# A change to a kernel

A Trainium2 kernel in raw Bass. Each change is traced through the code before it is run; then its result is given, and at the end why.

## The inputs

The reference program's inputs, by name, type and shape:

~~~text
x: float32 [2048, 256]
adj: int32 [2048, 2048]
L0_gnn_x2: float32 [2048, 256]
L0_gnn_v: float32 [2048, 256]
L1_gnn_in_W: float32 [256, 256]
L1_gnn_in_b: float32 [256]
L1_gnn_out_W: float32 [256, 256]
L1_gnn_out_b: float32 [256]
L1_gnn_r_W: float32 [256, 768]
L1_gnn_r_b: float32 [256]
L1_gnn_z_W: float32 [256, 768]
L1_gnn_z_b: float32 [256]
L1_gnn_h_W: float32 [256, 768]
L1_gnn_h_b: float32 [256]
L1_gnn_o1_W: float32 [256, 256]
L1_gnn_o1_b: float32 [256]
L1_gnn_o2_W: float32 [256, 256]
L1_gnn_o2_b: float32 [256]
L2_gnn_W_self: float32 [256, 256]
L2_gnn_b_self: float32 [256]
L2_gnn_W_nb: float32 [256, 256]
L2_gnn_b_nb: float32 [256]
L2_gnn_W_comb: float32 [512, 256]
L2_gnn_b_comb: float32 [256]
L3_gnn_WQ: float32 [256, 256]
L3_gnn_WK: float32 [256, 256]
L3_gnn_WV: float32 [256, 256]
L3_gnn_we: float32 [1, 32]
L3_gnn_be: float32 [1]
~~~

## The kernel

This version passes the check below. Parts that the changes do not touch are left out, as marked.

~~~python
from contextlib import ExitStack
import concourse.bass as bass
from concourse import mybir
ALU = mybir.AluOpType
ACT = mybir.ActivationFunctionType
F32 = mybir.dt.float32
F16 = mybir.dt.float16
BF16 = mybir.dt.bfloat16
I32 = mybir.dt.int32
AX_X = mybir.AxisListType.X
P = 128
N = 2048
D = 256
H = 8
HD = D // H
NT = N // P
DC = D // P
CW = 512
NC = N // CW
STEPS = 5
GATES = 3
EPS = 1e-5
BIG = 2.0 ** 100
STATE_SCALE = 1024.0
def split_halves(nc, eng, hi, lo, src, scale, hi_done):
    nc.vector.tensor_scalar(hi, src, scale, None, ALU.mult).then_inc(hi_done[0], 1)
    hi_done[1] += 1
    eng.wait_ge(hi_done[0], hi_done[1])
    return nc.vector.scalar_tensor_tensor(lo, src, scale, hi, ALU.mult, ALU.subtract)
HG = P // HD
def stack_head(queue, h, stack, hi, lo, order, done):
    fc, r = divmod(h, HG)
    for g, half in enumerate(order):
        queue.dma_start(stack[g * HD:(g + 1) * HD, h, :],
                        (hi, lo)[half][r * HD:(r + 1) * HD, fc, :]).then_inc(done, 16)
    return 16 * len(order)
Q_ORDER = (0, 0, 1, 1)
K_ORDER = (0, 1, 0, 1)
def masked_attention(nc, name, qs, ks, vs, X, adj_in, adj, hard, scale, out_scale, score_bias,
                     hot=None, stacks=(), x_rows=None):
    adj_tiles = adj.rearrange("(t p) n -> t p n", p=P)
    PAIRS = NT // 2
    UNITS = 2 * H
    LAST = PAIRS - 1
    TW = 1024 if hard else 512
    TC = N // TW
    SC = 2
    SW = N // SC
    NB = 4
    CREDIT = 2 * SC * H
    BANKS = [0, 1] if hard else [0, 1, 2, 0, 1, 2, 0, 2]
    EARLY = 2 if hard else 3
    OB = 2 if hard else 1
    low = -2.0 ** 60 if hard else -BIG
    PT = F16 if hard else F32
    with ExitStack() as ctx:
        def sb(n, shape, dt):
            return ctx.enter_context(nc.sbuf_tensor(name + n, shape, dt))
        def sem(n):
            return ctx.enter_context(nc.semaphore(name + n))
        mask = sb("mask", [P, 2, N], F32)
        S = sb("S", [P, NB, N], F32)
        pt_hi = sb("pt_hi", [P, 2, N], F16)
        pt_lo = None if hard else sb("pt_lo", [P, 2, N], F16)
        mn = sb("mn", [P, NB, SC], F32)
        sums = sb("sums", [P, 2, H], F32)
# ... lines 67 to 72 stand in the diff
        ps_O = ctx.enter_context(nc.psum_tensor(name + "psO", [P, OB, H, 2 * HD], F32))
        adj_landed = [sem(f"adj_landed{b}") for b in range(2)]
        adj_used = sem("adj_used")
        scores_ready = sem("scores_ready")
        masked = sem("masked")
# ... lines 78 to 84 stand in the diff
        o_used = sem("o_used")
        ident_ready = sem("ident_ready")
        unbiased = sem("unbiased") if hard else None
        first_mask = sem("first_mask")
        stack_landed = [sem(f"stack_landed{h}") for h in range(1, H)] if stacks else []
        x_landed = sem("x_landed")
        passed_dve = sem("passed_dve")
        passed_pool = sem("passed_pool")
        tail = sem("tail")
        block = ctx.enter_context(nc.Block())
        def spot(i, j):
            return UNITS * i + j, j, j % H, 2 * i + j // H
        def bank(b, c):
# ... lines 98 to 103 stand in the diff
            prologue()
            slot(0, 0)
            slot(0, 1)
            with eng.Fori(0, LAST) as i:
                for j in range(2, UNITS + 2):
                    slot(i, j)
            for j in range(2, UNITS + 2):
                slot(LAST, j)
        def previous(i, j, n):
            return not isinstance(i, int) or 0 <= UNITS * i + j - n < UNITS * PAIRS
        @block.sync
        def _(sp):
            if stacks:
                for h in range(1, H):
                    for stack in stacks:
                        stack_head(sp, h, *stack, stack_landed[h - 1])
            if x_rows is not None:
                for landed in stack_landed:
                    sp.wait_ge(landed, 16 * 4 * len(stacks))
                sp.dma_start(X[:], x_rows).then_inc(x_landed, 16)
            with sp.Fori(1, PAIRS) as i:
                for b in range(2):
                    sp.wait_ge(adj_used, 2 * i + b - 1)
                    sp.dma_start(adj_in[:, b, :],
                                 adj_tiles[bass.ds(2 * i + b, 1)].rearrange("o p n -> (o p) n")
                                 ).then_inc(adj_landed[b], 16)
        @block.gpsimd
        def _(pool):
            pool.memset(ident[:], 0.0).then_inc(ident_ready, 1)
# ... lines 133 to 159 stand in the diff
                u, b, h, q = spot(i, j)
                if stacks and 0 < j < H and chunks[0] == 0 and (not isinstance(i, int) or i == 0):
                    pe.wait_ge(stack_landed[h - 1], 16 * 4 * len(stacks))
                for c in chunks:
                    pe.wait_ge(masked, CREDIT - SC + SC * u + c + 1)
                    for k in range(SW // CW):
                        col = c * SW + k * CW
                        last = nc.tensor.matmul(ps_S[:, c, k * CW:(k + 1) * CW],
                                                qs[:, h, bass.ds(q * P, P)] if not isinstance(q, int)
                                                else qs[:, h, q * P:(q + 1) * P],
                                                ks[:, h, col:col + CW], start=True, stop=True)
                    last.then_inc(scores_ready, 1)
            def flip(i, j, c):
                u, b, h, q = spot(i, j)
# ... lines 174 to 183 stand in the diff
                last.then_inc(transposed, 1)
            def weigh(i, j):
                u, b, h, q = spot(i, j)
                if hard:
# ... lines 188 to 194 stand in the diff
                for t in range(NT):
                    for half in halves:
                        last = nc.tensor.matmul(ps_O[:, (j // H) % OB, h, :], half[:, b % 2, t * P:(t + 1) * P],
                                                vs[:, t, h, :], start=(t == 0 and half is pt_hi),
                                                stop=(t == NT - 1 and half is halves[-1]))
                last.then_inc(pv_done, 1)
            def slot(i, j):
                if valid(i, j):
                    for c in range(EARLY):
                        flip(i, j, c)
                if valid(i, j + 2):
                    scores(i, j + 2, [1])
                if previous(i, j, 1):
                    weigh(i, j - 1)
                if valid(i, j):
                    for c in range(EARLY, TC):
                        flip(i, j, c)
                if valid(i, j + 3):
                    scores(i, j + 3, [0])
            def prologue():
                pe.sem_inc(transposed, NB * TC)
                pe.sem_inc(pv_done, 2)
                pe.wait_ge(ident_ready, 2)
                for j in range(2):
                    scores(0, j, [0, 1])
                scores(0, 2, [0])
            run(pe, prologue, slot)
        @block.scalar
        def _(act):
            def exponent(i, j):
                u, b, h, q = spot(i, j)
                at = b % NB
                act.wait_ge(masked, CREDIT + SC * (u + 1))
                if hard:
                    act.wait_ge(transposed, TC * (u + 1))
                    nc.scalar.activation(hot[:, at, :], S[:, at, :], ACT.Exp, bias=mn[:, at, 1:2],
                                         scale=-1.0).then_inc(probs_ready, 1)
                else:
                    nc.scalar.activation(S[:, at, :], S[:, at, :], ACT.Exp, bias=mn[:, at, 1:2], scale=-1.0,
                                         accum_out=sums[:, (j // H) % 2, h:h + 1]).then_inc(probs_ready, 1)
            def high(i, j, c):
                u, b, h, q = spot(i, j)
                act.wait_ge(transposed, NB * TC + TC * u + c + 1)
                if c == 0:
# ... lines 239 to 244 stand in the diff
                nc.scalar.activation(o_low[:, (j // H) % 2, :, :], ps_O[:, (j // H) % OB, :, HD:2 * HD], ACT.Copy
                                     ).then_inc(olow_ready, 1)
            def slot(i, j):
# ... lines 248 to 253 stand in the diff
                    high(i, j, 0 if hard else TC - 1)
                if previous(i, j, 1) and (j - 1) % H == H - 1:
                    low_out(i, j - 1)
            def prologue():
# ... lines 258 to 263 stand in the diff
        def _(dve):
            def mask_chunk(i, j, c):
                u, b, h, q = spot(i, j)
                if h == 0 and c == 0:
                    dve.wait_ge(adj_used, q + 1)
                if c == 0:
                    if hard:
                        dve.wait_ge(probs_ready, u + 1)
                    else:
                        dve.wait_ge(transposed, TC * (u + 1))
                if c:
                    dve.wait_ge(masked, CREDIT + SC * u + c)
                dve.wait_ge(scores_ready, SC * u + c + 1)
                dve.sem_inc(passed_dve, 1)
                cols = slice(c * SW, (c + 1) * SW)
                nc.vector.tensor_tensor_reduce(S[:, b % NB, cols], ps_S[:, c, :], mask[:, (j // H) % 2, cols], -scale,
                                               mn[:, b % NB, 0:1] if c else -scale * low / 2 if hard else 3.0e38,
                                               ALU.add, ALU.min, accum_out=mn[:, b % NB, c:c + 1]).then_inc(masked, 1)
            def take_half(i, j):
                u, b, h, q = spot(i, j)
                dve.wait_ge(transposed, NB * TC + TC * (u + 1))
                dve.wait_ge(pv_done, u + 1)
                nc.vector.tensor_copy(pt_hi[:, b % 2, TW:2 * TW], ps_T[:, bank(b, 1)[0], :]).then_inc(half_read[1], 1)
            def low_half(i, j, c):
                u, b, h, q = spot(i, j)
                cols = slice(c * TW, (c + 1) * TW)
                dve.wait_ge(hi_ready, TC * u + c + 1)
                nc.vector.tensor_tensor(pt_lo[:, b % 2, cols], ps_T[:, bank(b, c)[0], :], pt_hi[:, b % 2, cols],
                                        ALU.subtract).then_inc(banks_used, 1)
            def add_halves(i, j):
                u, b, h, q = spot(i, j)
                at = (j // H) % 2
                dve.wait_ge(olow_ready, q + 1)
                nc.vector.tensor_tensor(o_sum[:, at], ps_O[:, (j // H) % OB, :, 0:HD], o_low[:, at], ALU.add
                                        ).then_inc(o_used, 1)
                if not hard:
                    nc.vector.reciprocal(rinv[:, at, :], sums[:, at, :]).then_inc(tail, 1)
            def normalise(i, j):
                u, b, h, q = spot(i, j)
                at = (j // H) % 2
                dve.wait_ge(tail, 2 * q + 1)
                dve.wait_ge(o_used, OB + q + 1)
                nc.vector.tensor_tensor(o_sum[:, at], o_sum[:, at],
                                        rinv[:, at, :].rearrange("p (h o) -> p h o", o=1).broadcast_to([P, H, HD]),
                                        ALU.mult).then_inc(tail, 1)
            def add_to_x(i, j):
                u, b, h, q = spot(i, j)
                at = (j // H) % 2
                if hard:
                    dve.wait_ge(o_used, OB + q + 1)
                else:
                    dve.wait_ge(tail, 2 * q + 2)
                if x_rows is not None:
                    dve.wait_ge(x_landed, 16)
                xq = X[:, q, :] if isinstance(q, int) else X[:, bass.ds(q, 1), :].rearrange("p o d -> p (o d)")
                nc.vector.scalar_tensor_tensor(xq, o_sum[:, at].rearrange("p h d -> p (h d)"), out_scale, xq,
                                               ALU.mult, ALU.add)
            def slot(i, j):
                ending = previous(i, j, 2) and (j - 2) % H == H - 1
                if valid(i, j + 2):
                    mask_chunk(i, j + 2, 0)
# ... lines 325 to 331 stand in the diff
                if ending and not hard:
                    normalise(i, j - 2)
                if valid(i, j + 2):
                    mask_chunk(i, j + 2, 1)
                if not hard and valid(i, j):
                    low_half(i, j, 2)
                    low_half(i, j, 3)
                if ending:
                    add_to_x(i, j - 2)
            def prologue():
                dve.sem_inc(masked, CREDIT)
# ... lines 343 to 349 stand in the diff
                    first.then_inc(unbiased, 1)
                    dve.wait_ge(unbiased, 1)
                    first = nc.vector.tensor_scalar(mask[:, 0, :], mask[:, 0, :], score_bias, None, ALU.add)
                first.then_inc(first_mask, 1)
                dve.wait_ge(first_mask, 1)
                for j in range(2):
                    for c in range(SC):
                        mask_chunk(0, j, c)
            run(dve, prologue, slot)
def layer_norm(nc, name, X, ident=None, XT=None, halves=None, saved=None, beside=None, update=None):
    SAVES = 4
    PART = NT // SAVES
    with ExitStack() as ctx:
        def sb(n, shape, dt):
            return ctx.enter_context(nc.sbuf_tensor(name + n, shape, dt))
        def sem(n):
            return ctx.enter_context(nc.semaphore(name + n))
        stats = sb("stats", [P, NT, 6], F32)
        mean_var = sb("mean_var", [P, NT, 2], F32)
        eps = sb("eps", [P, 1], F32)
        std = sb("std", [P, NT], F32)
        rstd = sb("rstd", [P, NT], F32)
        if update is not None:
            jobs, func, bias, YT = update
            ps_y = ctx.enter_context(nc.psum_tensor(name + "ps_y", [P, 4, CW], F32))
            ps_back = ctx.enter_context(nc.psum_tensor(name + "ps_back", [P, 2, 2, D], F32))
            y_made = sem("y_made")
            y_ready = sem("y_ready")
            y_back = sem("y_back")
            x_updated = sem("x_updated")
        stats_done = sem("stats_done")
        moments_done = sem("moments_done")
        std_done = sem("std_done")
        rstd_done = sem("rstd_done")
        eps_done = sem("eps_done")
        normed = sem("normed")
        if XT is not None:
            ps = ctx.enter_context(nc.psum_tensor(name + "ps", [P, 2, CW], F32))
            flipped = sem("flipped")
            read = sem("read")
            hi_done = sem("hi_done")
        if saved is not None:
            written = sem("written")
        block = ctx.enter_context(nc.Block())
        groups = [(fc, c) for c in range(NC) for fc in range(DC)]
        @block.sync
        def _(sp):
            if beside is not None:
                beside.load(sp)
            if saved is not None:
                for k in range(SAVES):
                    tiles = slice(k * PART, (k + 1) * PART)
                    sp.wait_ge(normed, (k + 1) * PART)
                    sp.dma_start(saved[:, tiles, :], X[:, tiles, :]).then_inc(written, 16)
                sp.wait_ge(written, 16 * SAVES)
        @block.tensor
        def _(pe):
            def back(c):
                for n in range(2 * c, 2 * c + 2):
                    pe.wait_ge(y_ready, DC * (c + 1))
                    if n >= 2:
                        pe.wait_ge(x_updated, n - 1)
                    for k in range(2):
                        t = 2 * n + k
                        for fc in range(DC):
                            last = nc.tensor.transpose(ps_back[:, n % 2, k, fc * P:(fc + 1) * P],
                                                       YT[:, fc, t * P:(t + 1) * P], ident[:])
                    last.then_inc(y_back, 1)
            if update is not None:
                for c in range(NC):
                    for oc in range(DC):
                        n = c * DC + oc
                        if n >= 4:
                            pe.wait_ge(y_ready, n - 3)
                        for k, (W, src) in enumerate(jobs):
                            for kc in range(DC):
                                last = nc.tensor.matmul(ps_y[:, n % 4, :], W[:, kc, oc * P:(oc + 1) * P],
                                                        src[:, kc, c * CW:(c + 1) * CW], start=(k == 0 and kc == 0),
                                                        stop=(k == len(jobs) - 1 and kc == DC - 1))
                        last.then_inc(y_made, 1)
                    if c >= 1:
                        back(c - 1)
                back(NC - 1)
            if XT is not None:
                for n, (fc, c) in enumerate(groups):
# ... lines 435 to 437 left out
                    for k in range(CW // P):
                        last = nc.tensor.transpose(ps[:, n % 2, k * P:(k + 1) * P],
                                                   X[:, c * (CW // P) + k, fc * P:(fc + 1) * P], ident[:])
                    last.then_inc(flipped, 1)
# ... lines 442 to 444 left out
        def _(act):
            if update is not None:
                for n in range(NC * DC):
                    c, oc = divmod(n, DC)
# ... lines 449 to 454 left out
            if XT is not None:
                for n, (fc, c) in enumerate(groups):
                    act.wait_ge(flipped, n + 1)
                    nc.scalar.activation(XT[:, fc, c * CW:(c + 1) * CW], ps[:, n % 2, :], ACT.Copy
# ... lines 459 to 462 left out
        def _(dve):
# ... lines 464 to 468 left out
            for n in range(NT // 2):
                pair = slice(2 * n, 2 * n + 2)
                if update is not None:
                    dve.wait_ge(y_back, n + 1)
                    nc.vector.tensor_tensor(X[:, pair, :], ps_back[:, n % 2], X[:, pair, :], ALU.add
# ... lines 474 to 485 left out
            for t in range(NT):
                nc.vector.tensor_scalar(X[:, t, :], X[:, t, :], mean_var[:, t, 0:1], rstd[:, t:t + 1],
                                        ALU.subtract, ALU.mult).then_inc(normed, 1)
            if halves is not None:
                dve.wait_ge(normed, NT)
                nc.vector.tensor_scalar(halves[:, :, 0, :], X[:, :, :], STATE_SCALE, None, ALU.mult
                                        ).then_inc(hi_done, 1)
                dve.wait_ge(hi_done, 1)
                nc.vector.scalar_tensor_tensor(halves[:, :, 1, :], X[:, :, :], STATE_SCALE, halves[:, :, 0, :],
                                               ALU.mult, ALU.subtract)
            if beside is not None:
                beside.degree_parts(dve)
class GatedWeights:
    EACH = GATES * D // 2
    def __init__(self, nc, ctx, ins, G, cparts, gate_bias, sel):
        def sb(n, shape, dt):
            return ctx.enter_context(nc.sbuf_tensor("gw_" + n, shape, dt))
        def sem(n):
            return ctx.enter_context(nc.semaphore("gw_" + n))
        self.nc, self.ins, self.G, self.cparts, self.gate_bias, self.sel = nc, ins, G, cparts, gate_bias, sel
        self.W = [sb("W0", [P, DC, D], F32), sb("W1", [P, DC, D], F32)]
        self.part = sb("part", [P, 2 * DC, GATES, D], F32)
# ... lines 508 to 511 left out
        self.ps = ctx.enter_context(nc.psum_tensor("gw_ps", [P, 2, 2, CW], F32))
        self.psc = ctx.enter_context(nc.psum_tensor("gw_psc", [6, 2, CW], F32))
# ... lines 514 to 520 left out
    def load(self, sp):
# ... lines 522 to 526 left out
        for g, n in enumerate("rzh"):
            w = ins[n + "WT"]
            sp.dma_start(self.part[:, :, g, :], w[0:2 * D, :].rearrange("(c p) f -> p c f", p=P)
# ... lines 530 to 533 left out
    def products(self, pe):
        nc, EACH = self.nc, self.EACH
        pflat = self.part[:].rearrange("p c g f -> p c (g f)")
        pe.wait_ge(self.landed, 16 * self.loads)
        pe.wait_ge(self.chain, 2)
        for half in range(2):
            for s in range(2):
                for kc in range(DC):
                    last = nc.tensor.matmul(self.psc[:, half, 0:EACH], self.bcol[:, s, kc, :],
                                            pflat[:, s * DC + kc, half * EACH:(half + 1) * EACH],
                                            start=(s == 0 and kc == 0), stop=(s == 1 and kc == DC - 1))
        last.then_inc(self.cmade, 1)
        for n in range(2 * DC):
            s, fc = divmod(n, DC)
            if n >= 2:
                pe.wait_ge(self.taken, n - 1)
            for half in range(2):
                for kc in range(DC):
                    last = nc.tensor.matmul(self.ps[:, n % 2, half, 0:EACH], self.W[s][:, kc, fc * P:(fc + 1) * P],
                                            pflat[:, s * DC + kc, half * EACH:(half + 1) * EACH],
                                            start=(kc == 0), stop=(kc == DC - 1))
            last.then_inc(self.made, 1)
    def copies(self, act):
        Gflat = self.G[:].rearrange("p c g f -> p c (g f)")
        for n in range(2 * DC):
            act.wait_ge(self.made, n + 1)
            self.nc.scalar.activation(Gflat[:, n, :].rearrange("p (a e) -> p a e", a=2),
                                      self.ps[:, n % 2, :, 0:self.EACH], ACT.Copy).then_inc(self.taken, 1)
# ... lines 562 to 574 left out
    def degree_parts(self, dve):
# ... lines 576 to 579 left out
        link(nc.vector.tensor_tensor(c_all[:], c_all[:], piece[:, 0, :], ALU.subtract))
        link(nc.vector.tensor_copy(piece[:, 1, :], c_all[:]))
        link(nc.vector.tensor_tensor(piece[:, 2, :], c_all[:], piece[:, 1, :], ALU.subtract))
        link(nc.vector.tensor_scalar(c_all[:], piece[:, 0, :], sel[:, 0:1], None, ALU.mult))
        for k in (1, 2):
            link(nc.vector.scalar_tensor_tensor(c_all[:], piece[:, k, :], sel[:, k:k + 1], c_all[:],
                                                ALU.mult, ALU.add))
        nc.vector.tensor_copy(self.cparts[:], c_all[:])
def soft_inputs(nc, xT, x2T, v, adj, adj_in, ks_stack, qs_stack, vs, in_scale):
    with ExitStack() as ctx:
        def sb(n, shape, dt):
            return ctx.enter_context(nc.sbuf_tensor("si_" + n, shape, dt))
        def sem(n):
            return ctx.enter_context(nc.semaphore("si_" + n))
        raw = [sb(f"raw{n}", [P, DC, N], F32) for n in range(2)]
        raw_v = sb("raw_v", [P, NT * H, HD], F32)
        landed = [[sem(f"landed{n}_{fc}") for fc in range(DC)] for n in range(2)]
        v_landed = sem("v_landed")
        adj_landed = sem("adj_landed")
# ... lines 599 to 604 left out
        def _(sp):
# ... lines 606 to 608 left out
            sp.dma_start(raw_v[:].rearrange("p (t h) d -> p t (h d)", h=H),
# ... lines 610 to 614 left out
            for b in range(2):
                sp.dma_start(adj_in[:, b, :], adj[b * P:(b + 1) * P, :]).then_inc(adj_landed, 16)
            sp.wait_ge(stacked, total)
            sp.wait_ge(adj_landed, 32)
# ... lines 619 to 628 left out
def build_adjacency(nc, adj, stage, A, AT, halves, kept, deg_rows, ident16):
    TPC = CW // P
    GROUP = P // NC
    TBANKS = 3
    with ExitStack() as ctx:
        row_sum = ctx.enter_context(nc.sbuf_tensor("ba_row_sum", [P, NT], F32))
        row_cols = ctx.enter_context(nc.sbuf_tensor("ba_row_cols", [P, NT, P], F16))
        ones_cols = ctx.enter_context(nc.sbuf_tensor("ba_ones_cols", [P, NC, P], F16))
        ps_T = ctx.enter_context(nc.psum_tensor("ba_ps", [P, TBANKS, 8 * P], F16))
        ps_deg = ctx.enter_context(nc.psum_tensor("ba_deg", [P, CW], F32))
# ... lines 639 to 654 left out
        def _(act):
            for t in range(NT):
                act.wait_ge(landed[t % 2], 16 * (t // 2 + 1))
                nc.scalar.activation(A[:, t, :], stage[:, t % 2, :], ACT.Copy, accum_out=row_sum[:, t:t + 1]
                                     ).then_inc(cast, 1)
        @block.tensor
        def _(pe):
            pe.wait_ge(cols_ready, 1)
            for t in range(NT):
                pe.wait_ge(cast, t + 1)
                for g in range(2):
# ... lines 666 to 668 left out
                    for k in range(8):
                        last = nc.tensor.transpose(ps_T[:, n % TBANKS, k * P:(k + 1) * P],
                                                   A[:, t, (8 * g + k) * P:(8 * g + k + 1) * P], ident16[:])
                    last.then_inc(flipped, 1)
# ... lines 673 to 683 left out
                for c in range(NC):
                    last = nc.tensor.matmul(ps_deg[:], ones_cols[:, c, :], A[:, t, c * CW:(c + 1) * CW],
                                            start=(t == 0 and c == 0), stop=(t == NT - 1 and c == NC - 1))
            last.then_inc(summed, 1)
        @block.vector
        def _(dve):
# ... lines 690 to 695 left out
            for t in range(NT):
                at = t // TPC * GROUP
                dve.wait_ge(cast, t + 1)
                nc.vector.tensor_copy(row_cols[:, t, at:at + 3], row_sum[:, t:t + 1].broadcast_to([P, 3])
                                      ).then_inc(cols_ready, 1)
                for g in range(2):
                    n = 2 * t + g
                    dve.wait_ge(flipped, n + 1)
                    nc.vector.tensor_copy(AT[:, 8 * g:8 * g + 8, t * P:(t + 1) * P],
                                          ps_T[:, n % TBANKS, :].rearrange("p (k i) -> p k i", i=P)
# ... lines 706 to 709 left out
def gated_steps(nc, A, AT, ST, halves, G, cparts, deg_rows, gate_bias, ident, work, kept):
    with ExitStack() as ctx:
        def sb(n, shape, dt):
            return ctx.enter_context(nc.sbuf_tensor("gs_" + n, shape, dt))
        def sem(n):
            return ctx.enter_context(nc.semaphore("gs_" + n))
# ... lines 716 to 723 left out
        ps_T = kept[:, DC:2 * DC, :]
# ... lines 725 to 737 left out
        TB = NT // 2
        TC = TB // NC
        LATE = list(range(TB - TC, TB))
        EARLY = list(range(TB - TC))
        READY_TILES = 2 * len(EARLY)
        def steps(eng, chunk):
            for c in range(NC):
                chunk(0, c, c, False, c == NC - 1)
            with eng.Fori(1, STEPS) as s:
                chunk(s, 0, s * NC, True, False)
                with eng.Fori(1, NC - 1) as c:
# ... lines 749 to 752 left out
        def summed_before(s, c, m):
            return kept[:, c * DC + m - DC, :] if isinstance(s, int) and c < 2 and m >= DC else None
        def columns(c):
            return slice(c * CW, (c + 1) * CW) if isinstance(c, int) else bass.ds(c * CW, CW)
        @block.tensor
        def _(pe):
            pe.sem_inc(gate_read, 2)
            pe.sem_inc(gate_ready, 1)
            def flip(s, banks, late):
                for x, b in enumerate(banks):
                    k = turn(s, late, x)
                    pe.wait_ge(lo_done, k + 1)
                    for i in range(2):
                        for fc in range(DC):
                            at, t = (i * DC + fc) * P, 2 * b + i
                            last = nc.tensor.transpose(ps_T[:, b % 2, at:at + P], ST[:, fc, t * P:(t + 1) * P],
                                                       ident[:])
                    last.then_inc(flipped, 1)
            def chunk(s, c, n, first, last_chunk):
# ... lines 772 to 774 left out
                for m in range(MB):
# ... lines 776 to 778 left out
                    for t in range(NT):
# ... lines 780 to 783 left out
                        for half in range(2):
                            last = nc.tensor.matmul(ps_msg[m], halves[:, t, half, fc * P:(fc + 1) * P],
                                                    src[:, t, columns(c)], start=(t == 0 and half == 0),
                                                    stop=(t == NT - 1 and half == 1))
                    last.then_inc(summed, 1)
                for g in range(GATES):
# ... lines 790 to 792 left out
                    for oc in range(DC):
                        k = g * DC + oc
                        pe.wait_ge(gate_read, GB * n + k + 1)
                        pe.sem_inc(passed_pe, 1)
                        out = ps_gate[:, k % 2, :]
                        cols = slice(oc * P, (oc + 1) * P)
                        nc.tensor.matmul(out, cparts[:, g * D + oc * P:g * D + (oc + 1) * P],
                                         deg_rows[:, columns(c)], start=True, stop=False)
                        if g < 2:
                            for kc in range(DC):
                                nc.tensor.matmul(out, G[:, 2 * DC + kc, g, cols], ST[:, kc, columns(c)],
                                                 start=False, stop=False)
                        for m in range(MB):
                            pe.wait_ge(msg_ready, 1 + MB * n + m + 1)
                            last = nc.tensor.matmul(out, G[:, m, g, cols], msg[:, m, :], start=False,
                                                    stop=(g < 2 and m == MB - 1))
                        if g == 2:
                            pe.wait_ge(rs_ready, DC * (n + 1))
                            for kc in range(DC):
                                last = nc.tensor.matmul(out, G[:, 2 * DC + kc, g, cols], r[:, kc, :],
                                                        start=False, stop=(kc == DC - 1))
                        last.then_inc(gate_ready, 1)
            steps(pe, chunk)
        @block.scalar
        def _(act):
            act.sem_inc(msg_ready, 1)
            def high(s, banks, late):
                for x, b in enumerate(banks):
                    act.wait_ge(flipped, turn(s, late, x) + 1)
                    nc.scalar.activation(halves[:, 2 * b:2 * b + 2, 0, :],
                                         ps_T[:, b % 2, :].rearrange("p (k f) -> p k f", k=2), ACT.Copy,
                                         scale=STATE_SCALE).then_inc(hi_done, 1)
            def chunk(s, c, n, first, last_chunk):
                if first:
                    high(s, LATE, True)
                for m in range(MB):
# ... lines 829 to 831 left out
                    else:
                        act.sem_inc(summed, 1)
                    if m == 0:
                        act.wait_ge(gate_ready, 1 + GB * n)
                    nc.scalar.activation(msg[:, m, :], ps_msg[m] if before is None else before, ACT.Copy, scale=1.0 / STATE_SCALE
# ... lines 837 to 848 left out
        def _(dve):
            dve.sem_inc(delta, 1)
            dve.sem_inc(lo_done, 2)
            def low_half(s, banks, late):
                for x, b in enumerate(banks):
                    dve.wait_ge(hi_done, turn(s, late, x) + 1)
                    nc.vector.scalar_tensor_tensor(halves[:, 2 * b:2 * b + 2, 1, :],
                                                   ps_T[:, b % 2, :].rearrange("p (k f) -> p k f", k=2), STATE_SCALE,
                                                   halves[:, 2 * b:2 * b + 2, 0, :], ALU.mult, ALU.subtract
                                                   ).then_inc(lo_done, 1)
            def chunk(s, c, n, first, last_chunk):
                if first:
                    low_half(s, LATE, True)
                st = ST[:, :, columns(c)]
                for oc in range(DC):
                    dve.wait_ge(gate_read, 2 + GB * n + oc + 1)
                    nc.vector.tensor_tensor(r[:, oc, :], r[:, oc, :], ST[:, oc, columns(c)], ALU.mult
                                            ).then_inc(rs_ready, 1)
                if last_chunk:
                    low_half(s, EARLY, False)
                dve.wait_ge(gate_read, 2 + GB * (n + 1))
                nc.vector.tensor_tensor(cand[:], cand[:], st, ALU.subtract).then_inc(delta, 1)
                dve.wait_ge(delta, 1 + 3 * n + 1)
                nc.vector.tensor_tensor(cand[:], cand[:], z, ALU.mult).then_inc(delta, 1)
# ... lines 873 to 875 left out
def feature_matmul(nc, name, YT, jobs, funcs, beside=()):
    func, bias = funcs
    with ExitStack() as ctx:
        ps = ctx.enter_context(nc.psum_tensor(name + "ps", [P, 4, CW], F32))
# ... lines 880 to 892 left out
        def _(pe):
            for n, (c, oc) in enumerate(banks):
                if n >= 4:
                    pe.wait_ge(read, n - 3)
                for k, (W, XT) in enumerate(jobs):
                    for kc in range(DC):
                        last = nc.tensor.matmul(ps[:, n % 4, :], W[:, kc, oc * P:(oc + 1) * P],
                                                XT[:, kc, c * CW:(c + 1) * CW], start=(k == 0 and kc == 0),
                                                stop=(k == len(jobs) - 1 and kc == DC - 1))
                last.then_inc(made, 1)
# ... lines 903 to 908 left out
class MeanWeights:
    def __init__(self, nc, ctx, srcs, Wx, Wa, bias):
        def sb(n, shape, dt):
            return ctx.enter_context(nc.sbuf_tensor("mw_" + n, shape, dt))
# ... lines 913 to 917 left out
        self.ps = ctx.enter_context(nc.psum_tensor("mw_ps", [P, 2, DC, D], F32))
        self.psb = ctx.enter_context(nc.psum_tensor("mw_psb", [P, DC], F32))
# ... lines 920 to 928 left out
    def products(self, pe):
# ... lines 930 to 936 left out
        for oc in range(DC):
            for s in range(2):
                for kc in range(DC):
                    last = nc.tensor.matmul(self.psb[:, oc:oc + 1], C[:, s * DC + kc, oc * P:(oc + 1) * P],
                                            self.b[:, s, kc:kc + 1], start=(s == 0 and kc == 0),
                                            stop=(s == 1 and kc == DC - 1))
        last.then_inc(self.made, 1)
# ... lines 944 to 950 left out
def mean_neighbours(nc, AT, halves, agg, deg_rows, ones16, weights):
    with ExitStack() as ctx:
        rdeg = ctx.enter_context(nc.sbuf_tensor("mn_rdeg", [P, 2, CW], F32))
        top = ctx.enter_context(nc.sbuf_tensor("mn_top", [P, 2, CW], F32))
        ps = ctx.enter_context(nc.psum_tensor("mn_ps", [P, 2, DC, CW], F32))
        ps_deg = ctx.enter_context(nc.psum_tensor("mn_ps_deg", [P, CW], F32))
# ... lines 957 to 966 left out
        def _(pe):
            for c in range(NC):
                cols = slice(c * CW, (c + 1) * CW)
                if c >= 1:
                    pe.wait_ge(chain, 2 * c - 1)
                nc.tensor.matmul(ps_deg[:], ones16[0:1, :], deg_rows[0:1, cols], start=True, stop=True
# ... lines 973 to 975 left out
                for fc in range(DC):
                    for t in range(NT):
                        for half in range(2):
                            last = nc.tensor.matmul(ps[:, c % 2, fc, :], halves[:, t, half, fc * P:(fc + 1) * P],
                                                    AT[:, t, cols], start=(t == 0 and half == 0),
                                                    stop=(t == NT - 1 and half == 1))
                    last.then_inc(made, 1)
# ... lines 983 to 985 left out
        def _(dve):
            for c in range(NC):
                dve.wait_ge(degrees, c + 1)
                nc.vector.tensor_scalar(top[:, c % 2, :], ps_deg[:], 1.0, STATE_SCALE, ALU.max, ALU.mult
# ... lines 990 to 993 left out
                for fc in range(DC):
                    dve.wait_ge(made, DC * c + fc + 1)
                    nc.vector.tensor_tensor(agg[:, fc, c * CW:(c + 1) * CW], ps[:, c % 2, fc, :], rdeg[:, c % 2, :],
                                            ALU.mult).then_inc(read, 1)
                if c == 1:
                    mean_weights.copies(dve)
def hard_inputs(nc, XT, adj, adj_in, WQT, WKT, WVT, we, be, qs, ks, vs, score_bias, q_scale, k_scale, v_scale):
    SCALING = float(HD) ** -0.5
    with ExitStack() as ctx:
        def sb(n, shape, dt):
            return ctx.enter_context(nc.sbuf_tensor("hi_" + n, shape, dt))
        def sem(n):
            return ctx.enter_context(nc.semaphore("hi_" + n))
        W = [sb(f"W{n}", [P, DC, D], F32) for n in range(3)]
        full = [sb(f"full{n}", [P, DC, N], F32) for n in range(2)]
        hi = [sb(f"hi{n}", [P, DC, N], F16) for n in range(2)]
        lo = [sb(f"lo{n}", [P, DC, N], F16) for n in range(2)]
# ... lines 1011 to 1013 left out
        ps = ctx.enter_context(nc.psum_tensor("hi_ps", [P, 4, CW], F32))
        psv = ctx.enter_context(nc.psum_tensor("hi_psv", [P, 2, CW], F32))
# ... lines 1016 to 1027 left out
        EACH = NC * DC
# ... lines 1029 to 1031 left out
        def _(sp):
# ... lines 1033 to 1038 left out
            for b in range(2):
                sp.dma_start(adj_in[:, b, :], adj[b * P:(b + 1) * P, :]).then_inc(stacked, 16)
# ... lines 1041 to 1048 left out
        def _(pe):
            def project(ms):
                for m in ms:
# ... lines 1052 to 1054 left out
                    for kc in range(DC):
                        last = nc.tensor.matmul(ps[:, m % 4, :], W[n][:, kc, oc * P:(oc + 1) * P],
                                                XT[:, kc, c * CW:(c + 1) * CW], start=(kc == 0),
                                                stop=(kc == DC - 1))
                    last.then_inc(made, 1)
            def values(ts):
                for t in ts:
                    if t >= 2:
                        pe.wait_ge(vread, t - 1)
                    for kc in range(DC):
                        last = nc.tensor.matmul(psv[:, t % 2, 0:D], XT[:, kc, t * P:(t + 1) * P], W[2][:, kc, :],
                                                start=(kc == 0), stop=(kc == DC - 1))
                    last.then_inc(vmade, 1)
# ... lines 1068 to 1073 left out
        def _(act):
            act.wait_ge(consts, 1)
            for m, (n, oc, c) in enumerate(banks):
                act.wait_ge(made, m + 1)
                cols = slice(c * CW, (c + 1) * CW)
                nc.scalar.activation(full[n][:, oc, cols], ps[:, m % 4, :], ACT.Identity,
# ... lines 1080 to 1082 left out
                nc.scalar.activation(hi[n][:, oc, cols], full[n][:, oc, cols], ACT.Copy).then_inc(high_done, 1)
        @block.vector
        def _(dve):
            def low(ms):
                for m in ms:
                    n, oc, c = banks[m]
                    cols = slice(c * CW, (c + 1) * CW)
                    dve.wait_ge(high_done, m + 1)
                    nc.vector.tensor_tensor(lo[n][:, oc, cols], full[n][:, oc, cols], hi[n][:, oc, cols],
                                            ALU.subtract).then_inc(halves_done, 1)
            def values(ts):
                for t in ts:
                    dve.wait_ge(vmade, t + 1)
                    pv = psv[:, t % 2, 0:D].rearrange("p (h d) -> p h d", h=H)
# ... lines 1097 to 1100 left out
            nc.vector.tensor_scalar(score_bias[:], be_raw[:], q_scale * k_scale, None, ALU.mult)
            nc.vector.tensor_scalar(we_col[:, 1:2], we_col[:, 0:1], k_scale, None, ALU.mult).then_inc(consts, 1)
            low(range(EACH))
            values(range(V_FIRST))
            low(range(EACH, 2 * EACH))
# ... lines 1106 to 1115 left out
def resnorm_kernel(nc, ins, out, spill):
    rows = "(t p) d -> p t d"
    ctx = ExitStack()
    with ctx:
        def sb(scope, name, shape, dt):
            return scope.enter_context(nc.sbuf_tensor(name, shape, dt))
# ... lines 1122 to 1130 left out
        G = sb(ctx, "G", [P, 3 * DC, GATES, D], F32)
        side = G[:].rearrange("p c g f -> p (c g f)")[:, 0:DC * N]
# ... lines 1133 to 1138 left out
        with ExitStack() as att:
            qs = sb(att, "qs0", [P, H, N], F16)
            ks = sb(att, "ks0", [P, H, N], F16)
            vs = sb(att, "vs0", [P, NT, H, 2 * HD], F16)
            adj_in = sb(att, "adj_in0", [P, 2, N], I32)
# ... lines 1144 to 1146 left out
            soft_inputs(nc, ins["xT"], ins["x2T"], ins["L0_gnn_v"], ins["adj"], adj_in, *stacks, vs, IN_SCALE)
            masked_attention(nc, "a0_", qs, ks, vs, X, adj_in, ins["adj"], False,
                             float(HD) ** -0.5 / IN_SCALE ** 2, 1.0 / IN_SCALE, None, stacks=stacks,
                             x_rows=ins["x"].rearrange(rows, p=P))
        with ExitStack() as graph:
            AT = sb(graph, "AT", [P, NT, N], F16)
            halves = sb(graph, "halves", [P, NT, 2, D], F16)
            ST = sb(graph, "ST", [P, DC, N], F32)
            deg_rows = sb(graph, "deg_rows", [6, N], F16)
# ... lines 1156 to 1158 left out
            with ExitStack() as propagation:
                A = sb(propagation, "A", [P, NT, N], F16)
                kept = propagation.enter_context(nc.psum_tensor("kept", [P, 2 * DC, CW], F32))
# ... lines 1162 to 1164 left out
            with ExitStack() as read_out:
# ... lines 1166 to 1168 left out
                HT = sb(read_out, "HT", [P, DC, N], F32)
# ... lines 1170 to 1175 left out
            with ExitStack() as mean:
                agg = sb(mean, "agg", [P, DC, N], F32)
                YT = sb(mean, "YT", [P, DC, N], F32)
# ... lines 1179 to 1184 left out
                XT = side.rearrange("p (c n) -> p c n", c=DC)
                layer_norm(nc, "n2_", X, ident, XT, update=([(Wx, ST), (Wa, agg)], ACT.Relu, mb, YT))
        Q_SCALE, K_SCALE, V_SCALE = 64.0, 256.0, 64.0
        with ExitStack() as att:
            qs = sb(att, "qs3", [P, H, N], F16)
            ks = sb(att, "ks3", [P, H, N], F16)
            vs = sb(att, "vs3", [P, NT, H, 2 * HD], F16)
            score_bias = sb(att, "score_bias", [P, 1], F32)
            adj_in = sb(att, "adj_in3", [P, 2, N], I32)
            hard_inputs(nc, XT, ins["adj"], adj_in, ins["WQT"], ins["WKT"], ins["WVT"], ins["L3_gnn_we"],
                        ins["L3_gnn_be"], qs, ks, vs, score_bias, Q_SCALE, K_SCALE, V_SCALE)
            masked_attention(nc, "a3_", qs, ks, vs, X, adj_in, ins["adj"], True, 2.0 ** 66, 1.0 / (V_SCALE * H),
# ... lines 1197 to 1229 left out
~~~

## The check

Each version is built for the chip and then run in the instruction-level simulator with its race detector on. The run must end, and the outputs must be finite and agree with the reference within bounds. A version can fail by a data race, a semaphore race, a deadlock, NaN or inf, wrong values, a read of memory that it has not written, or a refusal by the build. The simulator fills memory that was never written with NaN and refuses most reads of bytes that still belong to an earlier tile.

## Change 1, to the kernel above

~~~diff
--- before.py
+++ after.py
@@ -67,6 +67,7 @@
         rinv = sb("rinv", [P, 2, H], F32)
         o_low = sb("o_low", [P, 2, H, HD], F32)
         o_sum = sb("o_sum", [P, 2, H, HD], F32)
+        pt_full = None if hard else sb("pt_full", [P, 2, TW], F32)
         ident = sb("ident", [P, P], PT)
         ps_S = ctx.enter_context(nc.psum_tensor(name + "psS", [P, SC, SW], F32))
         ps_T = ctx.enter_context(nc.psum_tensor(name + "psT", [P, max(BANKS) + 1, TW], PT))
@@ -78,7 +79,9 @@
         probs_ready = sem("probs_ready")
         transposed = sem("transposed")
         hi_ready = sem("hi_ready")
+        first_used = sem("first_used")
         banks_used = sem("banks_used")
+        pool_low = sem("pool_low")
         half_read = [sem(f"half_read{c}") for c in range(2)]
         pv_done = sem("pv_done")
         olow_ready = sem("olow_ready")
@@ -98,6 +101,17 @@
             n = (TC * b + c) % len(BANKS)
             back = next(d for d in range(1, len(BANKS) + 1) if BANKS[(n - d) % len(BANKS)] == BANKS[n])
             return BANKS[n], back
+        def bank_free(pe, i, j, c):
+            u, b = spot(i, j)[:2]
+            back = bank(b, c)[1]
+            if hard:
+                pe.wait_ge(half_read[c], u + 1)
+                return
+            units, user = divmod(c - back, TC)
+            if user == 0:
+                pe.wait_ge(first_used, 2 + u + units + 1)
+            else:
+                pe.wait_ge(banks_used, (TC - 1) * (2 + u + units) + user)
         def valid(i, j):
             return not isinstance(i, int) or UNITS * i + j < UNITS * PAIRS
         def run(eng, prologue, slot):
@@ -133,27 +147,59 @@
             pool.wait_ge(ident_ready, 1)
             pool.affine_select(out=ident[:], in_=ident[:], compare_op=ALU.not_equal, fill=1.0, base=0,
                                pattern=[[-1, P]], channel_multiplier=1).then_inc(ident_ready, 1)
-            def make_mask(i, b):
-                if not isinstance(i, int):
-                    pool.wait_ge(adj_landed[b], 16 * i)
-                pool.wait_ge(masked, CREDIT + SC * H * (2 * i + b - 1))
-                pool.sem_inc(passed_pool, 1)
-                if hard:
+            if hard:
+                def make_mask(i, b):
+                    if not isinstance(i, int):
+                        pool.wait_ge(adj_landed[b], 16 * i)
+                    pool.wait_ge(masked, CREDIT + SC * H * (2 * i + b - 1))
+                    pool.sem_inc(passed_pool, 1)
                     nc.gpsimd.tensor_scalar(mask[:, b, :], adj_in[:, b, :], 0.0, low, ALU.is_le, ALU.mult
                                             ).then_inc(unbiased, 1)
                     pool.wait_ge(unbiased, 2 * i + b + 1)
                     pool.sem_inc(passed_pool, 1)
                     nc.gpsimd.tensor_scalar(mask[:, b, :], mask[:, b, :], score_bias, None, ALU.add
                                             ).then_inc(adj_used, 1)
-                else:
-                    nc.gpsimd.tensor_scalar(mask[:, b, :], adj_in[:, b, :], 0.0, low, ALU.is_le, ALU.mult
-                                            ).then_inc(adj_used, 1)
-            pool.wait_ge(first_mask, 1)
-            pool.sem_inc(adj_used, 1)
-            make_mask(0, 1)
-            with pool.Fori(1, PAIRS) as i:
-                for b in range(2):
-                    make_mask(i, b)
+                pool.wait_ge(first_mask, 1)
+                pool.sem_inc(adj_used, 1)
+                make_mask(0, 1)
+                with pool.Fori(1, PAIRS) as i:
+                    for b in range(2):
+                        make_mask(i, b)
+            else:
+                PARTS = 4
+                MW = N // PARTS
+                def low_first(i, j):
+                    u, b, h, q = spot(i, j)
+                    pool.wait_ge(first_used, 2 + u + 1)
+                    nc.gpsimd.tensor_tensor(pt_lo[:, b % 2, 0:TW], pt_full[:, b % 2, :], pt_hi[:, b % 2, 0:TW],
+                                            ALU.subtract).then_inc(pool_low, 1)
+                def mask_part(i, j):
+                    u, b, h, q = spot(i, j)
+                    at = (j // H + 1) % 2
+                    cols = slice(h * MW, (h + 1) * MW)
+                    if h == 0:
+                        if at == 0:
+                            pool.wait_ge(adj_landed[0], 16 * (i + 1))
+                        elif not isinstance(i, int):
+                            pool.wait_ge(adj_landed[1], 16 * i)
+                        pool.wait_ge(masked, CREDIT + SC * H * q)
+                        pool.sem_inc(passed_pool, 1)
+                    part = nc.gpsimd.tensor_scalar(mask[:, at, cols], adj_in[:, at, cols], 0.0, low, ALU.is_le,
+                                                   ALU.mult)
+                    if h == PARTS - 1:
+                        part.then_inc(adj_used, 1)
+                def pair(i, last):
+                    for j in range(UNITS):
+                        low_first(i, j)
+                        if j % H < PARTS and not (last and j >= H):
+                            mask_part(i, j)
+                pool.sem_inc(pool_low, 2)
+                pool.wait_ge(first_mask, 1)
+                pool.sem_inc(adj_used, 1)
+                pair(0, False)
+                with pool.Fori(1, LAST) as i:
+                    pair(i, False)
+                pair(LAST, True)
         @block.tensor
         def _(pe):
             def scores(i, j, chunks):
@@ -174,10 +220,7 @@
                 src = hot[:, b % NB, :] if hard else S[:, b % NB, :]
                 at, back = bank(b, c)
                 pe.wait_ge(probs_ready, (NB if hard else 0) + u + 1)
-                if hard:
-                    pe.wait_ge(half_read[c], u + 1)
-                else:
-                    pe.wait_ge(banks_used, len(BANKS) + TC * u + c + 1 - back)
+                bank_free(pe, i, j, c)
                 for k in range(TW // P):
                     last = nc.tensor.transpose(ps_T[:, at, k * P:(k + 1) * P],
                                                src[:, c * TW + k * P:c * TW + (k + 1) * P], ident[:])
@@ -188,7 +231,8 @@
                     for c in range(TC):
                         pe.wait_ge(half_read[c], u + 2)
                 else:
-                    pe.wait_ge(banks_used, len(BANKS) + TC * (u + 1))
+                    pe.wait_ge(banks_used, (TC - 1) * (2 + u + 1))
+                    pe.wait_ge(pool_low, 2 + u + 1)
                 if h == 0:
                     pe.wait_ge(o_used, q + 1)
                 halves = [pt_hi] if hard else [pt_hi, pt_lo]
@@ -239,6 +283,10 @@
                     act.wait_ge(pv_done, u + 1)
                 nc.scalar.activation(pt_hi[:, b % 2, c * TW:(c + 1) * TW], ps_T[:, bank(b, c)[0], :], ACT.Copy
                                      ).then_inc(half_read[c] if hard else hi_ready, 1)
+            def copy_first(i, j):
+                u, b, h, q = spot(i, j)
+                act.wait_ge(pool_low, u + 1)
+                nc.scalar.activation(pt_full[:, b % 2, :], ps_T[:, bank(b, 0)[0], :], ACT.Copy).then_inc(first_used, 1)
             def low_out(i, j):
                 u, b, h, q = spot(i, j)
                 act.wait_ge(pv_done, 2 + u + 1)
@@ -248,6 +296,8 @@
                 if not hard and valid(i, j):
                     for c in range(TC - 1):
                         high(i, j, c)
+                        if c == 0:
+                            copy_first(i, j)
                 if valid(i, j + 1):
                     exponent(i, j + 1)
                 if valid(i, j):
@@ -258,6 +308,8 @@
                 if hard:
                     act.sem_inc(half_read[0], 1)
                     act.sem_inc(probs_ready, NB)
+                else:
+                    act.sem_inc(first_used, 2)
                 exponent(0, 0)
             run(act, prologue, slot)
         @block.vector
@@ -325,7 +377,6 @@
                 if ending:
                     add_halves(i, j - 2)
                 if not hard and valid(i, j):
-                    low_half(i, j, 0)
                     low_half(i, j, 1)
                 if hard and valid(i, j):
                     take_half(i, j)
@@ -343,7 +394,7 @@
                 if hard:
                     dve.sem_inc(half_read[1], 1)
                 else:
-                    dve.sem_inc(banks_used, len(BANKS))
+                    dve.sem_inc(banks_used, 2 * (TC - 1))
                 dve.sem_inc(o_used, OB)
                 first = nc.vector.tensor_scalar(mask[:, 0, :], adj_in[:, 0, :], 0.0, low, ALU.is_le, ALU.mult)
                 if hard:
~~~

### Trace

1. The diff in order.
 - `pt_full` [P, 2, 512] F32, soft call only: 4096 bytes a partition.
 - New semaphores `first_used` and `pool_low`.
 - `bank_free` replaces the single `banks_used` wait of `flip`.
 - Pool: the hard branch keeps `make_mask`. The soft branch gets `low_first`, `mask_part` and `pair`.
 - PE `weigh` waits on `banks_used` at three per unit, and on `pool_low`.
 - ACT: `copy_first` after `high(i, j, 0)`, and `first_used` starts at 2.
 - DVE: `low_half(i, j, 0)` is removed, and the `banks_used` credit becomes 2 * 3 = 6.

2. Space, in bytes per partition during soft attention: mask 16384, S 32768, pt_hi and pt_lo 16384, mn, sums and rinv 160, o_low and o_sum 4096, ident 512, pt_full 4096, qs and ks 65536, vs 16384, adj_in 16384, X 16384, G 18432. These add up to 207520. The Trainium skill's SBUF page leaves about 208 KiB, so about 5300 bytes remain for the outer constants on lines 1122 to 1130 and 1133 to 1138, which are left out. The printed names, such as `cparts` (768 columns) and the outer ident, are small. The printed lines show no overflow, though the margin is thin.

3. Do the new bank waits name the right previous user? `BANKS` is [0,1,2,0,1,2,0,2], and `back` for n = 0..7 comes out as 2,5,3,3,3,3,3,2. `banks_used` after chunk k (1..3) of unit v is 6 + 3v + k, and `first_used` after unit v is 3 + v.
 - Even unit, c=0: divmod(-2, 4) = (-1, 2). The wait is 3(u+1)+2 = 3u+5, equal to 6+3(u-1)+2.
 - Even, c=1: (-1, 0), `first_used` >= u+2, the copy of unit u-1.
 - Even, c=2: (-1, 3), 3u+6, which is chunk 3 of unit u-1. c=3: (0, 0), `first_used` >= u+3, the same unit's copy.
 - Odd, c=0,1,2: users 1, 2, 3 of unit u-1. c=3: (0, 1), chunk 1 of the same unit.
 At u=0 the largest wait on an earlier unit is 6 on `banks_used`, which the credit meets. Every count agrees.

4. For user 0 the bank has two readers, `high` and `copy_first`. Both are on ACT, `copy_first` is later, and the skill calls ScalarE's queue strict FIFO, so the later increment covers the earlier read. The removed `low_half(0)` was the other reader before the change and is gone.

5. Who writes the operands of `low_first`? `copy_first` writes `pt_full[:, b % 2, :]` from PSUM, and `high(i, j, 0)` before it writes `pt_hi[:, b % 2, 0:TW]`. Pool waits `first_used` >= u+3, after both. Both are SBUF, so Pool never touches PSUM. Overwriting `pt_full` waits `pool_low` >= u+1; after unit u-2 the value is 2+(u-2)+1 = u+1, correct. Overwriting `pt_lo` needs PE finished with unit u-2: `high` at c=0 carries `act.wait_ge(pv_done, u + 1)`, and that reaches Pool through `first_used`. `weigh` waits `pool_low` >= u+3, the same unit's low part, and `banks_used` >= 3(u+3), which is 6+3u+3. Closed.

6. Could Pool stall the chain? For unit 0, ACT runs high(0) and copy_first with credit 2, Pool subtracts, and PE's weigh comes one slot later. At h == 0 of block q Pool waits `masked` >= 32+16q, meaning units 0 to 8q-1 are masked. Pool has just passed `first_used` for unit 8q, whose scores were masked earlier still. No cycle appears. PE's `flip` of c=3 waits for things ACT and DVE do from chunks 0 and 1 of that unit, which are flipped first.

7. Are the mask halves ordered against their readers? Mask for block q+1 goes into slot (q+1)%2, last read by block q-1, covered by the `masked` wait. The parts cover 4 * 512 = 2048 columns, with one increment on the last part. `adj_used` starts at 1 after mask 0, mask q+1 makes it q+2, and DVE waits q+1 for block q. Correct.

8. Are the adjacency reads ordered against the loads? SP, for i = 1..7, loads tile 2i+b into `adj_in[:, b, :]` and adds 16 to `adj_landed[b]`.
 - First trip, `pair(0, False)`: j=0 gives at=1 and tile 1, preloaded by `soft_inputs`; skipping the wait is right. j=8 gives at=0, tile 2, wait 16*(0+1) on `adj_landed[0]`. Right.
 - Middle trip, i=3 in the Fori: at=1 is tile 7, wait 16*3 by `elif not isinstance(i, int)`. at=0 is tile 8, wait 64. Right.
 - Last, `pair(LAST, True)` with LAST = 7, a Python int: for j=0, at = (0+1)%2 = 1. `if at == 0` is false, and `elif not isinstance(i, int)` is false as well. No wait on `adj_landed[1]` is emitted, although the tile needed is 15, loaded by SP at i=7, b=1.

9. Does anything else order that load before Pool's reads of `adj_in[:, 1, cols]` in parts j=0..3? SP issues it after `adj_used` >= 2*7+1-1 = 14, reached when mask 13 is made in Pool's pair 6. That orders the DMA after the old read only. Its completion is signalled solely on `adj_landed[1]`, reaching 112, and the last Pool wait on that semaphore is 16*6 = 96. The wait `adj_landed[0]` >= 112 belongs to tile 14, issued earlier. The skill's DMA page says that DMAs are not ordered with each other even on one engine, and only the full completion count shows landed data. `masked` comes from DVE and says nothing about the load. The old loop, `Fori(1, PAIRS)`, kept i = 7 symbolic and so emitted the wait.

10. The remaining operands are ordinary: the Pool `tensor_scalar` is the former one on narrower columns, and the hard branch has its former waits.

11. Weighing: the counters and the `pt_full` handshake hold. The last pair's read of tile 15 has no ordering with the DMA that writes it. In simulated time the load would probably land well before, so values could be right, but the missing edge exists on every schedule and is what the race detector looks for. The tight SBUF margin is the smaller risk. Forecast: a data race on `adj_in[:, 1, :]`.

Verdict before the run: it fails with a data race (chance of passing: 6 in 100).

### Result

The version failed with a data race.

~~~text
RaceCondition: Single-core race (core 0)
READ(adj_in0) without proper synchronization with prior op WRITE(adj_in0) that updates a0_adj_landed1 to 112, but this READ only waited on a0_adj_landed1 >= 96. The prior op is SDMA packets on HWDGE queue of SP (qSPDynamicHW) engines 0,1,2,3,4,5,6,7,8,9,10,11,12,13,14,15 (#89 on engine 0).
Prior Instruction I-215 :  SP DMACopy out=[dt.int32@adj_in0_set+2048:[[4096, 128], [1, 2048]], R64[SP_bcreg0_lo:SP_bcreg0_hi]] in=[dt.int32@in_adj_dram_set:R[SP_tmp_213][[2048, 128], [1, 2048]], R64[SP_bcreg0_lo:SP_bcreg0_hi]] queue=qSPDynamicHW mode=Copy oob_is_err=True cce_op=AluOpType.bypass single_packet=False ant_dge_precooked=True  update:S[a0_adj_landed1]+=16
Current Instruction I-380 :  PL TensorScalarPtr out=[dt.float32@a0_mask_set+2048:[[4096, 128], [1, 512]]] in=[dt.int32@adj_in0_set+2048:[[4096, 128], [1, 512]], 0, -1267650600228229400000000000000] op0=AluOpType.is_le reverse0=False op1=AluOpType.mult reverse1=False apply_transpose=False is_tensor_scalar_addr=False is_scalar_tensor_tensor=False is_tensor_tensor_scan=False negate_second_output=False 
~~~

## Trying a fix

Steps 8 and 9 found this fault: in `pair(LAST, True)` the integer 7 skips the `elif`, so I-380 reads tile 15 in `adj_in0` knowing only `a0_adj_landed1` >= 96, while I-215 raises it to 112. The repair must emit `16 * i` for every nonzero trip.

~~~diff
--- before.py
+++ after.py
@@ -181,5 +181,5 @@
                         if at == 0:
                             pool.wait_ge(adj_landed[0], 16 * (i + 1))
-                        elif not isinstance(i, int):
+                        elif not isinstance(i, int) or i > 0:
                             pool.wait_ge(adj_landed[1], 16 * i)
                         pool.wait_ge(masked, CREDIT + SC * H * q)
~~~

With `i` equal to 7 the wait is for 112, the count after SP's seventh load into half 1, and all four parts follow it on Pool. Trip 0 still skips it for the preloaded tile. That load needs only `adj_used` >= 14, given in pair 6, so no cycle arises. No buffer or counter changes. The race appeared in the last pair, so little code remains to hide another fault, apart from the later layers and the value comparison. Chance of passing: 94 in 100.

The patched version passed the check.

The run bears out the missing wait. The patch cures the fault, adds no order beyond what tile 15 needs, and gives up nothing of the change. The branch for `at == 0` has its wait on all its trips, so no other place needs mending. The simulator passed it; the patched version was not run on a chip.

## Why change 1 failed

The deciding rule is from the Trainium skill's DMA page: only the full semaphore count shows that a DMA's data has landed. Before the change, `pool.Fori(1, PAIRS)` kept `i` symbolic on trip 7, so `pool.wait_ge(adj_landed[b], 16 * i)` protected this read. A chip has no ordering here either and could build the mask from tile 13's values; whether the load would in practice arrive late was not run.

The trace in hindsight. The forecast was right. Step 8 decided it by running the peeled trip with `i` as an int, and step 9 recounted both semaphore values. Step 2 rested on the left-out outer constants; the space doubt is settled, because the failing version was built and ran. The bank waits of step 3, the `pt_full` handshake of steps 4 and 5 and the deadlock question of step 6 are settled for the simulator by the patched version, which differs only in the one condition. The trace named no second fault, and the run showed none.

To carry over. When a change peels a trip off a hardware loop, evaluate every `isinstance(i, int)` guard with the peeled index. A guard written for trip 0 can silently drop the DMA completion wait of the last trip.
